# A change to a kernel

A Trainium2 kernel in raw Bass. Each change is traced through the code before it is run; then its result is given, and at the end why.

## The inputs

From the reference program:

~~~python
kernel_name = 'mk_adj_preln_d2_adj_r2_1cca96'
~~~

The reference program's inputs, by name, type and shape:

~~~text
x: float32 [32, 256, 256]
adj: int32 [32, 256, 256]
L0_gnn_W: float32 [256, 256]
L0_gnn_a: float32 [512, 1]
L1_gnn_W1: float32 [256, 512]
L1_gnn_att_src1: float32 [4, 128]
L1_gnn_att_dst1: float32 [4, 128]
L1_gnn_b1: float32 [512]
L1_gnn_W2: float32 [512, 256]
L1_gnn_att_src2: float32 [1, 256]
L1_gnn_att_dst2: float32 [1, 256]
L1_gnn_b2: float32 [256]
~~~

## The kernel

This version passes the check below. Parts that the changes do not touch are left out, as marked.

~~~python
from contextlib import ExitStack
import concourse.bass as bass
from concourse import mybir
ALU = mybir.AluOpType
ACT = mybir.ActivationFunctionType
F32 = mybir.dt.float32
BF16 = mybir.dt.bfloat16
I32 = mybir.dt.int32
P = 128
FAR = float(2 ** 53)
HUGE = 3.0e38
SLOPE = 0.2
EPS = 1e-5
class Graph:
    def __init__(self, pair, offset):
        self.pair, self.offset = pair, offset
        self.side = offset % 2
# ... lines 18 to 23 left out
    def count(self, each=1, part=None):
        part = each if part is None else part
        return self.pair * (2 * each) + (self.offset * each + part)
    def count_side(self, each=16):
        return self.pair * each + (self.offset // 2 + 1) * each
    def exists(self):
        return not isinstance(self.pair, int) or self.offset >= 0
def gat_kernel(nc, x, adj, W0, a0, W1, as1, ad1, b1, W2, as2, ad2, b2, out):
    G, NN, D = x.shape
    H, F = as1.shape
    T = NN // P
    KC = D // P
    assert T == 2 and KC == 2 and F == P and H * F == 512 and G % 2 == 0 and W2.shape[1] == D
# ... lines 37 to 39 left out
    with ExitStack() as ctx:
# ... lines 41 to 48 left out
        w0 = sb("w0", [P, KC, D + 2])
        w1 = sb("w1", [P, KC, H * F])
        w2 = sb("w2", [P, H, D + 2])
        a0_bc = sb("a0_bc", [P, 2, D])
        a1_bc = sb("a1_bc", [P, 2, H * F])
        a2_bc = sb("a2_bc", [P, 2, D])
        wa1 = sb("wa1", [P, KC, 2 * H])
        wa_prod = sb("wa_prod", [P, D])
        b1c = sb("b1c", [P, H])
        b1m1 = sb("b1m1", [P, H])
        b2_bc = sb("b2_bc", [P, D])
        ident = sb("ident", [P, P])
        ident_h = sb("ident_h", [P, P], BF16)
        no_self = sb("no_self", [P, T, NN], BF16)
        neg_half = sb("neg_half", [P, T])
        x_sb = two("x_sb", [P, T, D])
        adj_sb = two("adj_sb", [P, T, NN], I32)
        edges = two("edges", [P, T, NN], BF16)
# ... lines 67 to 71 left out
        h0 = two("h0", [P, T, D])
        h0T = two("h0T", [P, KC, NN])
        neg = two("neg", [P, T, NN], BF16)
        neg1 = two("neg1", [P, T, NN], BF16)
        cols0 = two("cols0", [P, T, 2])
        src0 = two("src0", [P, NN])
        s0 = two("s0", [P, T, NN])
        shift0 = two("shift0", [P, T])
        den0 = two("den0", [P, T])
        rden0 = two("rden0", [P, T])
        p0 = two("p0", [P, T, NN])
        wh = two("wh", [P, T, D])
        pos = two("pos", [P, T, D])
        x1a = two("x1a", [P, T, D])
        x1 = two("x1", [P, T, D])
        stats1 = two("stats1", [P, T, 6])
        mv1 = two("mv1", [P, T, 2])
        veps1 = two("veps1", [P, T])
        rstd1 = two("rstd1", [P, T])
        h1 = two("h1", [P, T, D])
        h1T = two("h1T", [P, KC, NN])
        x1b = two("x1b", [P, T, D])
        cols1 = two("cols1", [P, T, 2 * H])
        xl1 = two("xl1", [P, T, H * F])
        src1 = two("src1", [P, H, NN])
# ... lines 97 to 102 left out
        p1T = two("p1T", [P, H, T * NN])
# ... lines 104 to 106 left out
        xl2 = two("xl2", [P, T, D + 2])
        src2 = two("src2", [P, NN])
        s2 = two("s2", [P, T, NN])
        shift2 = two("shift2", [P, T])
        den2 = two("den2", [P, T])
        rden2 = two("rden2", [P, T])
        p2 = two("p2", [P, T, NN])
        p2T = two("p2T", [P, T * NN])
        y = two("y", [P, T, D])
        tr = [bank("tr0"), bank("tr1")]
        mm = [bank("mm0"), bank("mm1")]
        bc = [bank("bc0"), bank("bc1")]
        ps_w = bank("ps_w")
        ps_c = bank("ps_c")
        wh_bank = [ps_w, ps_c]
        c1_ps = ps_c[:, 512 - 2 * H * T:].rearrange("p (t c) -> p t c", t=T)
        w0_in, w1_in, w2_in = sem("w0_in"), sem("w1_in"), sem("w2_in")
        x_in = [sem("x_in0"), sem("x_in1")]
        adj_in = [sem("adj_in0"), sem("adj_in1")]
        out_done = [sem("out_done0"), sem("out_done1")]
        const_step, const_ready = sem("const_step"), sem("const_ready")
        wa_step, wa0_ready, wa_ready = sem("wa_step"), sem("wa0_ready"), sem("wa_ready")
        edges_ready, stats_step, mv_ready = sem("edges_ready"), sem("stats_step"), sem("mv_ready")
        ln_step, h0_ready = sem("ln_step"), sem("h0_ready")
        h0T_ps, h0T_ready, edgesT_ps, neg_ready = sem("h0T_ps"), sem("h0T_ready"), sem("edgesT_ps"), sem("neg_ready")
        cols0_ready, wh_ps, wh_ready = sem("cols0_ready"), sem("wh_ps"), sem("wh_ready")
        bc0_ps, src0_ready, lk0_done, s0_ready = sem("bc0_ps"), sem("src0_ready"), sem("lk0_done"), sem("s0_ready")
        p0_ready, rden0_ready, neg1_ready = sem("p0_ready"), sem("rden0_ready"), sem("neg1_ready")
        hp_ps, pos_ready, x1a_done, x1_ready = sem("hp_ps"), sem("pos_ready"), sem("x1a_done"), sem("x1_ready")
        stats1_step, mv1_ready, veps1_done, rstd1_ready, h1_ready = (
            sem("stats1_step"), sem("mv1_ready"), sem("veps1_done"), sem("rstd1_ready"), sem("h1_ready"))
        h1T_ps, h1T_ready, x1b_ready = sem("h1T_ps"), sem("h1T_ready"), sem("x1b_ready")
        c1_ps_ready, cols1_ready, xl1_ps, xl1_ready = sem("c1_ps_ready"), sem("cols1_ready"), sem("xl1_ps"), sem("xl1_ready")
        bc1_ps, src1_ready, lk1_done, s1_ready = sem("bc1_ps"), sem("src1_ready"), sem("lk1_done"), sem("s1_ready")
        e1_ready, rden1_ready, p1_ready = sem("e1_ready"), sem("rden1_ready"), sem("p1_ready")
        p1T_ps, p1T_ready, o1_ps, ex_ready, rl_done, h2T_ready = (
            sem("p1T_ps"), sem("p1T_ready"), sem("o1_ps"), sem("ex_ready"), sem("rl_done"), sem("h2T_ready"))
        xl2_ps, xl2_ready = sem("xl2_ps"), sem("xl2_ready")
        bc2_ps, src2_ready, lk2_done, s2_ready = sem("bc2_ps"), sem("src2_ready"), sem("lk2_done"), sem("s2_ready")
        p2_ready, rden2_ready, p2T_ps, p2T_ready = sem("p2_ready"), sem("rden2_ready"), sem("p2T_ps"), sem("p2T_ready")
        o2_ps, y_ready = sem("o2_ps"), sem("y_ready")
        def run(eng, body, between=lambda: None):
            def step(t, pair=0):
                def graph(k):
                    return Graph(pair, k) if 0 <= k < G else None
                body(graph(t), graph(t - 1), graph(t + 1), graph(t + 2))
            step(-2)
            step(-1)
            between()
            for t in (0, 1, 2):
                step(t)
            with eng.Fori(0, (G - 6) // 2) as pair:
                step(3, pair)
                step(4, pair)
            for t in range(G - 3, G + 1):
                step(t)
        held_dve, held_pool = sem("held_dve"), sem("held_pool")
        def hold(eng, signal, value, held):
            eng.wait_ge(signal, value)
            eng.sem_inc(held, 1)
        block = ctx.enter_context(nc.Block())
        @block.sync
        def _(sp):
            def load(g, k):
                sp.dma_start(x_sb[k][:], xv[g]).then_inc(x_in[k], 16)
                sp.dma_start(adj_sb[k][:], adjv[g]).then_inc(adj_in[k], 16)
            load(0, 0)
            sp.dma_start(w0[:, :, 0:D], W0.rearrange("(c p) f -> p c f", p=P)).then_inc(w0_in, 16)
            sp.dma_start(a0_bc[:], a0.rearrange("(s f) o -> o s f", s=2).broadcast_to([P, 2, D])).then_inc(w0_in, 16)
            load(1, 1)
            sp.dma_start(w1[:], W1.rearrange("(c p) f -> p c f", p=P)).then_inc(w1_in, 16)
            sp.dma_start(a1_bc[:, 0, :], as1.rearrange("(o h) f -> o (h f)", o=1).broadcast_to([P, H * F])).then_inc(w1_in, 16)
            sp.dma_start(a1_bc[:, 1, :], ad1.rearrange("(o h) f -> o (h f)", o=1).broadcast_to([P, H * F])).then_inc(w1_in, 16)
            sp.dma_start(w2[:, :, 0:D], W2.rearrange("(h p) f -> p h f", p=P)).then_inc(w2_in, 16)
            sp.dma_start(a2_bc[:, 0, :], as2.broadcast_to([P, D])).then_inc(w2_in, 16)
            sp.dma_start(a2_bc[:, 1, :], ad2.broadcast_to([P, D])).then_inc(w2_in, 16)
            sp.dma_start(b1c[:], b1.rearrange("(h p) -> p h", p=P), allow_slow_non_contiguous=True).then_inc(w2_in, 16)
            sp.dma_start(b2_bc[:], b2.rearrange("(o f) -> o f", o=1).broadcast_to([P, D])).then_inc(w2_in, 16)
            def body(A, C, B, N):
                if C:
                    sp.wait_ge(y_ready, C.count(T))
                    sp.dma_start(outv[C.index()], y[C.side][:]).then_inc(out_done[C.side], 16)
                if B and N and (not isinstance(N.pair, int) or N.offset < G - 1):
                    nxt = B + 2
                    sp.wait_ge(x1a_done, B.count())
                    sp.wait_ge(edges_ready, B.count())
                    sp.dma_start(x_sb[B.side][:], xv[nxt.index()]).then_inc(x_in[B.side], 16)
                    sp.dma_start(adj_sb[B.side][:], adjv[nxt.index()]).then_inc(adj_in[B.side], 16)
            run(sp, body)
            sp.wait_ge(out_done[0], 16 * (G // 2))
            sp.wait_ge(out_done[1], 16 * (G // 2))
        @block.gpsimd
        def _(pool):
            k = 0
            for t_, v in ((ident, 0.0), (ident_h, 0.0), (no_self, 1.0), (neg_half, -0.5)):
                pool.memset(t_[:], v).then_inc(const_step, 1)
            pool.wait_ge(const_step, 4)
            for t_, v in [(ident[:], 1.0), (ident_h[:], 1.0)] + [(no_self[:, t, t * P:(t + 1) * P], 0.0) for t in range(T)]:
                pool.affine_select(out=t_, in_=t_, compare_op=ALU.not_equal, fill=v, base=0,
                                   pattern=[[-1, P]], channel_multiplier=1).then_inc(const_ready, 1)
            def body(A, C, B, N):
                def scale_p(h):
                    pool.wait_ge(rden1_ready, A.count(H, h + 1))
                    pool.tensor_tensor(p1[a][:, h], e1[a][:, h], rden1[a][:, h, :].unsqueeze(2).to_broadcast([P, T, NN]),
                                       ALU.mult).then_inc(p1_ready, 1)
                if N:
                    n = N.side
                    if (N - 2).exists():
                        pool.wait_ge(edgesT_ps, (N - 2).count())
                    hold(pool, adj_in[n], N.count_side(), held_pool)
                    pool.tensor_scalar(edges[n][:], adj_sb[n][:], 0.0, None, ALU.is_gt).then_inc(edges_ready, 1)
# ... lines 218 to 223 stand in the diff
                    pool.tensor_scalar(nmean[n][:], mv[n][:, :, 0], -1.0, None, ALU.mult).then_inc(ln_step, 1)
# ... lines 225 to 234 stand in the diff
                    hold(pool, ln_step, N.count(3), held_pool)
                    for t in range(T):
# ... lines 237 to 251 stand in the diff
                        pool.wait_ge(y_ready, (A - 2).count(T))
                    for t in range(T):
                        pool.tensor_tensor(x1b[a][:, t, :], x1[a][:, t, :], b2_bc[:], ALU.add).then_inc(x1b_ready, 1)
            run(pool, body)
        @block.scalar
        def _(act):
            def body(A, C, B, N):
                if A:
                    a = A.side
                if B:
# ... lines 262 to 275 stand in the diff
                    act.copy(xl1[a][:, t, :], mm[t][:]).then_inc(xl1_ready, 1)
                def xl2_out(t):
                    act.wait_ge(xl2_ps, C.count(T, t + 1))
# ... lines 279 to 355 stand in the diff
            def fold(w, width, w_bc, dst, parts, start):
                n = start
                for c in range(w.shape[1]):
                    for s in range(2):
                        for h in range(parts):
                            cut = slice(h * width, (h + 1) * width)
                            if n:
                                dve.wait_ge(wa_step, n)
                            dve.tensor_tensor_reduce(wa_prod[:, 0:width], w[:, c, cut], w_bc[:, s, cut],
                                                     (1.0, 1.0 - SLOPE)[s], 0.0, ALU.mult, ALU.add,
                                                     dst[:, c, s * parts + h:s * parts + h + 1]).then_inc(wa_step, 1)
                            n += 1
                return n
            dve.wait_ge(w0_in, 32)
            folded = fold(w0, D, a0_bc, w0[:, :, D:], 1, 0)
            def softmax_head(lk_done, s_ready, g, each, first, ps, src, col, s, shift, mask):
                for t in range(T):
                    dve.scalar_tensor_tensor(out=s[:, t, :], in0=ps, scalar=col(t), in1=src,
                                             op0=ALU.add, op1=ALU.max).then_inc(lk_done, 1)
                hold(dve, lk_done, g.count(each, first + T), held_dve)
                for t in range(T):
                    dve.tensor_tensor_reduce(s[:, t, :], s[:, t, :], mask[:, t, :], -1.0, HUGE, ALU.add, ALU.min,
                                             shift(t)).then_inc(s_ready, 1)
            def body(A, C, B, N):
                if A:
                    a = A.side
                if B:
                    b = B.side
                if C:
                    c = C.side
                def head(h):
                    if h % 2 == 0:
                        dve.wait_ge(src1_ready, A.count(2, h // 2 + 1))
                    softmax_head(lk1_done, s1_ready, A, H * T, T * h, bc[1][:, (h % 2) * NN:(h % 2 + 1) * NN],
                                 src1[a][:, h, :], lambda t: cols1[a][:, t, H + h:H + h + 1], s1[a][:, h],
                                 lambda t: shift1[a][:, h, t:t + 1], neg1[a])
                def head_rden(h):
                    dve.wait_ge(e1_ready, A.count(H * T, T * h + 2))
                    dve.reciprocal(rden1[a][:, h, :], den1[a][:, h, :]).then_inc(rden1_ready, 1)
                def elu(h):
                    dve.wait_ge(ex_ready, A.count(H, h + 1))
                    dve.tensor_scalar(rl[a][:, h, :], mm[h % 2][:, 0:NN], b1m1[:, h:h + 1], -1.0,
                                      ALU.add, ALU.max).then_inc(rl_done, 1)
# ... lines 399 to 407 stand in the diff
                    for t in range(T):
                        dve.bn_stats(stats[n][:, t, :], x_sb[n][:, t, :]).then_inc(stats_step, 1)
                    if (N - 2).exists():
                        dve.wait_ge(h0_ready, (N - 2).count(T))
                    hold(dve, stats_step, N.count(T), held_dve)
# ... lines 413 to 452 stand in the diff
                                             in1=x_sb[b][:].rearrange("p t f -> p (t f)"),
                                             op0=ALU.mult, op1=ALU.add).then_inc(x1a_done, 1)
                    dve.wait_ge(x1a_done, B.count())
                    if (B - 2).exists():
                        dve.wait_ge(x1b_ready, (B - 2).count(T))
                    for t in range(T):
                        dve.tensor_tensor(x1[b][:, t, :], x1a[b][:, t, :], pos[b][:, t, :], ALU.add).then_inc(x1_ready, 1)
                    for t in range(T):
                        dve.wait_ge(x1_ready, B.count(T, t + 1))
                        dve.bn_stats(stats1[b][:, t, :], x1[b][:, t, :]).then_inc(stats1_step, 1)
                    hold(dve, stats1_step, B.count(T), held_dve)
# ... lines 464 to 471 stand in the diff
                    for t in range(T):
# ... lines 473 to 479 stand in the diff
                    dve.wait_ge(o2_ps, C.count())
                    if (C - 2).exists():
                        dve.wait_ge(out_done[c], (C - 2).count_side())
                    for t in range(T):
# ... lines 484 to 491 stand in the diff
                n = fold(w1, F, a1_bc, wa1, H, n)
                dve.wait_ge(w2_in, 16 * 5)
                n = fold(w2, D, a2_bc, w2[:, :, D:], 1, n)
                dve.tensor_scalar(b1m1[:], b1c[:], -1.0, None, ALU.add).then_inc(wa_step, 1)
                dve.wait_ge(wa_step, n + 1)
            run(dve, body, late_setup)
        FOLD0 = KC * 2
        FOLD_ALL = FOLD0 + KC * 2 * H + H * 2
        @block.tensor
        def _(pe):
            def turn(dst, src, width=P, eye=None):
                return pe.transpose(dst, src, (ident if eye is None else eye)[:])
            pe.wait_ge(const_ready, 4)
            pe.wait_ge(wa_step, FOLD0)
            def body(A, C, B, N):
                if A:
                    a = A.side
                if C:
# ... lines 510 to 527 stand in the diff
                    pe.wait_ge(p1T_ready, A.count(H, h + 1))
                    if h == 0:
                        pe.wait_ge(xl1_ready, A.count(T))
                    elif h >= 2:
                        pe.wait_ge(h2T_ready, A.count(H, h - 1))
                    for st in range(T):
                        last = pe.matmul(mm[h % 2][:, 0:NN], xl1[a][:, st, h * F:(h + 1) * F],
                                         p1T[a][:, h, st * NN:(st + 1) * NN], start=(st == 0), stop=(st == T - 1))
                    last.then_inc(o1_ps, 1)
                def spread(dst, col):
# ... lines 538 to 550 stand in the diff
                    for cc in range(KC):
                        last = pe.matmul(mm[t][:], h1T[a][:, cc, t * P:(t + 1) * P], w1[:, cc, :],
                                         start=(cc == 0), stop=(cc == KC - 1))
                    last.then_inc(xl1_ps, 1)
                def xl2_tile(t):
                    for h in range(H):
# ... lines 557 to 637 stand in the diff
                        pe.wait_ge(lk0_done, B.count(T))
                    else:
# ... lines 640 to 678 stand in the diff
def kernel(**inputs):
    import numpy as _np
    import concourse.bacc as _bacc
    from concourse import mybir as _mybir
    from concourse.bass_utils import run_bass_kernel_spmd as _run
    nc = _bacc.Bacc("TRN2", target_bir_lowering=False, num_devices=1)
    arrays, args = {}, []
    for name in _INS:
        a = _np.ascontiguousarray(inputs[name])
        arrays[f"in_{name}_dram"] = a
        args.append(nc.dram_tensor(f"in_{name}_dram", a.shape, _mybir.dt.from_np(a.dtype), kind="ExternalInput").ap())
    out = nc.dram_tensor("out_0_dram", inputs['x'].shape, _mybir.dt.float32, kind="ExternalOutput").ap()
    gat_kernel(nc, *args, out)
    r = _run(nc, [arrays], core_ids=[0])
    return r.results[0]["out_0_dram"]
~~~

## The check

Each version is built for the chip and then run in the instruction-level simulator with its race detector on. The run must end, and the outputs must be finite and agree with the reference within bounds. A version can fail by a data race, a semaphore race, a deadlock, NaN or inf, wrong values, a read of memory that it has not written, or a refusal by the build. The simulator fills memory that was never written with NaN and refuses most reads of bytes that still belong to an earlier tile.

## Change 1, to the kernel above

~~~diff
--- before.py
+++ after.py
@@ -218,6 +218,7 @@
                 if A:
                     a = A.side
                     scale_p(0)
+                    scale_p(1)
                 if N:
                     hold(pool, mv_ready, N.count(T), held_pool)
                     pool.tensor_scalar(veps[n][:], mv[n][:, :, 1], EPS, None, ALU.add).then_inc(ln_step, 1)
@@ -225,10 +226,14 @@
                     pool.wait_ge(ln_step, N.count(3, 2))
                     pool.tensor_tensor(rstd[n][:], veps[n][:], neg_half[:], ALU.pow).then_inc(ln_step, 1)
                 if A:
-                    scale_p(1)
-                if A:
                     scale_p(2)
                     scale_p(3)
+                if B:
+                    b = B.side
+                    hold(pool, mv1_ready, B.count(T), held_pool)
+                    pool.tensor_scalar(veps1[b][:], mv1[b][:, :, 1], EPS, None, ALU.add).then_inc(veps1_done, 1)
+                    pool.wait_ge(veps1_done, B.count())
+                    pool.tensor_tensor(rstd1[b][:], veps1[b][:], neg_half[:], ALU.pow).then_inc(rstd1_ready, 1)
                 if N:
                     if (N - 2).exists():
                         pool.wait_ge(h0T_ps, (N - 2).count())
@@ -237,15 +242,10 @@
                         pool.tensor_scalar(h0[n][:, t, :], x_sb[n][:, t, :], nmean[n][:, t:t + 1], rstd[n][:, t:t + 1],
                                            ALU.add, ALU.mult).then_inc(h0_ready, 1)
                 if B:
-                    b = B.side
                     if C:
                         pool.wait_ge(s2_ready, C.count(T))
                     pool.wait_ge(neg_ready, B.count())
                     pool.tensor_tensor(neg1[b][:], neg[b][:], no_self[:], ALU.mult).then_inc(neg1_ready, 1)
-                    hold(pool, mv1_ready, B.count(T), held_pool)
-                    pool.tensor_scalar(veps1[b][:], mv1[b][:, :, 1], EPS, None, ALU.add).then_inc(veps1_done, 1)
-                    pool.wait_ge(veps1_done, B.count())
-                    pool.tensor_tensor(rstd1[b][:], veps1[b][:], neg_half[:], ALU.pow).then_inc(rstd1_ready, 1)
                 if A:
                     pool.wait_ge(w2_in, 16 * 5)
                     if (A - 2).exists():
@@ -262,14 +262,16 @@
                     b = B.side
                 if C:
                     c = C.side
+                if N:
+                    n = N.side
                 def exps(h):
                     for t in range(T):
                         act.wait_ge(s1_ready, A.count(H * T, T * h + t + 1))
                         act.activation(e1[a][:, h, t, :], s1[a][:, h, t, :], ACT.Exp, bias=shift1[a][:, h, t:t + 1],
                                        scale=-1.0, accum_out=den1[a][:, h, t:t + 1]).then_inc(e1_ready, 1)
-                def scaled_src(k):
-                    act.wait_ge(bc1_ps, A.count(2, k + 1))
-                    act.mul(src1[a][:, 2 * k:2 * k + 2, :].rearrange("p h n -> p (h n)"), bc[1][:],
+                def scaled_src(g, k):
+                    act.wait_ge(bc1_ps, g.count(2, k + 1))
+                    act.mul(src1[g.side][:, 2 * k:2 * k + 2, :].rearrange("p h n -> p (h n)"), bc[1][:],
                             SLOPE).then_inc(src1_ready, 1)
                 def xl1_out(t):
                     act.wait_ge(xl1_ps, A.count(T, t + 1))
@@ -279,77 +281,74 @@
                     act.copy(xl2[c][:, t, :], mm[t][:, 0:D + 2]).then_inc(xl2_ready, 1)
                 def head_T(h):
                     act.wait_ge(p1T_ps, A.count(H, h + 1))
-                    act.copy(p1T[a][:, h, :], tr[h == 1][:]).then_inc(p1T_ready, 1)
+                    act.copy(p1T[a][:, h, :], tr[h % 2][:]).then_inc(p1T_ready, 1)
                 def head_exp(h):
                     act.wait_ge(o1_ps, A.count(H, h + 1))
                     act.activation(ex[a][:, h, :], mm[h % 2][:, 0:NN], ACT.Exp, bias=b1c[:, h:h + 1]).then_inc(ex_ready, 1)
-                if A:
-                    act.wait_ge(h1T_ps, A.count())
-                    act.activation(h1T[a][:].rearrange("p c n -> p (c n)"), tr[0][:], ACT.Relu).then_inc(h1T_ready, 1)
-                if B:
-                    act.wait_ge(h0T_ps, B.count())
-                    act.activation(h0T[b][:].rearrange("p c n -> p (c n)"), tr[1][:], ACT.Relu).then_inc(h0T_ready, 1)
-                    if (B - 2).exists():
-                        act.wait_ge(neg1_ready, (B - 2).count())
-                    act.wait_ge(edgesT_ps, B.count())
-                    act.activation(neg[b][:].rearrange("p t n -> p (t n)"), tr[0][:].bitcast(BF16)[:, 0:T * NN],
-                                   ACT.Copy, bias=-FAR, scale=FAR).then_inc(neg_ready, 1)
-                if A:
-                    scaled_src(0)
-                    exps(0)
-                if C:
-                    xl2_out(0)
-                if B:
-                    act.wait_ge(bc0_ps, B.count())
-                    act.mul(src0[b][:], bc[0][:, 0:NN], SLOPE).then_inc(src0_ready, 1)
-                if A:
-                    exps(1)
-                if C:
-                    xl2_out(1)
-                if A:
-                    scaled_src(1)
                 if B:
                     for t in range(T):
                         act.wait_ge(s0_ready, B.count(T, t + 1))
                         act.activation(p0[b][:, t, :], s0[b][:, t, :], ACT.Exp, bias=shift0[b][:, t:t + 1], scale=-1.0,
                                        accum_out=den0[b][:, t:t + 1]).then_inc(p0_ready, 1)
-                if A:
-                    xl1_out(0)
-                    head_T(0)
+                if C:
+                    xl2_out(0)
+                if A:
+                    exps(0)
                 if B:
                     act.wait_ge(rden0_ready, B.count())
                     for t in range(T):
                         act.activation(wh[b][:, t, :], wh_bank[t][:, 0:D], ACT.Copy,
                                        scale=rden0[b][:, t:t + 1]).then_inc(wh_ready, 1)
-                if A:
-                    exps(2)
-                    xl1_out(1)
-                if C:
-                    act.wait_ge(bc2_ps, C.count())
-                    act.mul(src2[c][:], bc[0][:, 0:NN], SLOPE).then_inc(src2_ready, 1)
-                if A:
-                    head_T(1)
+                if C:
+                    xl2_out(1)
+                if A:
+                    exps(1)
+                    xl1_out(0)
+                    scaled_src(A, 1)
                 if B:
                     act.wait_ge(hp_ps, B.count())
                     act.activation(pos[b][:].rearrange("p t f -> p (t f)"), ps_w[:], ACT.Relu,
                                    scale=1.0 - SLOPE).then_inc(pos_ready, 1)
+                if A:
+                    head_T(0)
+                    exps(2)
+                    xl1_out(1)
+                    head_T(1)
+                    head_exp(0)
+                    exps(3)
+                    head_T(2)
+                if C:
+                    act.wait_ge(bc2_ps, C.count())
+                    act.mul(src2[c][:], bc[0][:, 0:NN], SLOPE).then_inc(src2_ready, 1)
+                if A:
+                    head_exp(1)
+                if B:
+                    act.wait_ge(h1T_ps, B.count())
+                    act.activation(h1T[b][:].rearrange("p c n -> p (c n)"), tr[0][:], ACT.Relu).then_inc(h1T_ready, 1)
+                if A:
+                    head_T(3)
+                    head_exp(2)
                 if C:
                     for t in range(T):
                         act.wait_ge(s2_ready, C.count(T, t + 1))
                         act.activation(p2[c][:, t, :], s2[c][:, t, :], ACT.Exp, bias=shift2[c][:, t:t + 1], scale=-1.0,
                                        accum_out=den2[c][:, t:t + 1]).then_inc(p2_ready, 1)
-                if A:
-                    head_exp(0)
-                    exps(3)
-                    head_T(2)
-                    head_exp(1)
-                if C:
                     act.wait_ge(p2T_ps, C.count())
                     act.copy(p2T[c][:], tr[1][:]).then_inc(p2T_ready, 1)
                 if A:
-                    head_exp(2)
-                    head_T(3)
                     head_exp(3)
+                if B:
+                    scaled_src(B, 0)
+                if N:
+                    act.wait_ge(h0T_ps, N.count())
+                    act.activation(h0T[n][:].rearrange("p c n -> p (c n)"), tr[0][:], ACT.Relu).then_inc(h0T_ready, 1)
+                    if (N - 2).exists():
+                        act.wait_ge(neg1_ready, (N - 2).count())
+                    act.wait_ge(edgesT_ps, N.count())
+                    act.activation(neg[n][:].rearrange("p t n -> p (t n)"), tr[1][:].bitcast(BF16)[:, 0:T * NN],
+                                   ACT.Copy, bias=-FAR, scale=FAR).then_inc(neg_ready, 1)
+                    act.wait_ge(bc0_ps, N.count())
+                    act.mul(src0[n][:], bc[0][:, 0:NN], SLOPE).then_inc(src0_ready, 1)
             run(act, body)
         @block.vector
         def _(dve):
@@ -399,9 +398,20 @@
                     dve.wait_ge(rl_done, A.count(H, h + 1))
                     dve.scalar_tensor_tensor(out=h2T[a][:, h, :], in0=ex[a][:, h, :], scalar=1.0, in1=rl[a][:, h, :],
                                              op0=ALU.min, op1=ALU.add).then_inc(h2T_ready, 1)
-                if A:
-                    dve.wait_ge(c1_ps_ready, A.count())
-                    dve.tensor_copy(cols1[a][:], c1_ps).then_inc(cols1_ready, 1)
+                if B:
+                    dve.wait_ge(src0_ready, B.count())
+                    dve.wait_ge(neg_ready, B.count())
+                    softmax_head(lk0_done, s0_ready, B, T, 0, bc[0][:, 0:NN], src0[b][:],
+                                 lambda t: cols0[b][:, t, 1:2], s0[b], lambda t: shift0[b][:, t:t + 1], neg[b])
+                if A:
+                    dve.wait_ge(neg1_ready, A.count())
+                    head(0)
+                if B:
+                    dve.wait_ge(p0_ready, B.count(T))
+                    dve.reciprocal(rden0[b][:], den0[b][:]).then_inc(rden0_ready, 1)
+                if A:
+                    head(1)
+                    head_rden(0)
                 if N:
                     n = N.side
                     dve.wait_ge(x_in[n], N.count_side())
@@ -413,40 +423,8 @@
                     for t in range(T):
                         dve.bn_aggr(mv[n][:, t, :], stats[n][:, t, :]).then_inc(mv_ready, 1)
                 if A:
-                    dve.wait_ge(cols1_ready, A.count())
-                    dve.wait_ge(neg1_ready, A.count())
-                    head(0)
-                if B:
-                    dve.wait_ge(wh_ps, B.count(T))
-                    for t in range(T):
-                        dve.tensor_copy(cols0[b][:, t, :], wh_bank[t][:, D:D + 2]).then_inc(cols0_ready, 1)
-                if A:
-                    head(1)
-                    head_rden(0)
-                if B:
-                    dve.wait_ge(src0_ready, B.count())
-                    dve.wait_ge(neg_ready, B.count())
-                    dve.wait_ge(cols0_ready, B.count(T))
-                    softmax_head(lk0_done, s0_ready, B, T, 0, bc[0][:, 0:NN], src0[b][:],
-                                 lambda t: cols0[b][:, t, 1:2], s0[b], lambda t: shift0[b][:, t:t + 1], neg[b])
-                if A:
                     head_rden(1)
                     head(2)
-                if B:
-                    dve.wait_ge(p0_ready, B.count(T))
-                    dve.reciprocal(rden0[b][:], den0[b][:]).then_inc(rden0_ready, 1)
-                if C:
-                    dve.wait_ge(src2_ready, C.count())
-                    softmax_head(lk2_done, s2_ready, C, T, 0, bc[0][:, 0:NN], src2[c][:],
-                                 lambda t: xl2[c][:, t, D + 1:D + 2], s2[c], lambda t: shift2[c][:, t:t + 1], neg1[c])
-                if A:
-                    head_rden(2)
-                    head(3)
-                if C:
-                    dve.wait_ge(p2_ready, C.count(T))
-                    dve.reciprocal(rden2[c][:], den2[c][:]).then_inc(rden2_ready, 1)
-                if A:
-                    head_rden(3)
                 if B:
                     dve.wait_ge(pos_ready, B.count())
                     dve.scalar_tensor_tensor(out=x1a[b][:].rearrange("p t f -> p (t f)"), in0=ps_w[:], scalar=SLOPE,
@@ -464,8 +442,9 @@
                     for t in range(T):
                         dve.bn_aggr(mv1[b][:, t, :], stats1[b][:, t, :]).then_inc(mv1_ready, 1)
                 if A:
+                    head_rden(2)
+                    head(3)
                     elu(0)
-                    elu(1)
                 if B:
                     dve.wait_ge(rstd1_ready, B.count())
                     dve.wait_ge(mv1_ready, B.count(T))
@@ -473,7 +452,22 @@
                         dve.tensor_scalar(h1[b][:, t, :], x1[b][:, t, :], mv1[b][:, t, 0:1], rstd1[b][:, t:t + 1],
                                           ALU.subtract, ALU.mult).then_inc(h1_ready, 1)
                 if A:
+                    head_rden(3)
+                if C:
+                    dve.wait_ge(src2_ready, C.count())
+                    softmax_head(lk2_done, s2_ready, C, T, 0, bc[0][:, 0:NN], src2[c][:],
+                                 lambda t: xl2[c][:, t, D + 1:D + 2], s2[c], lambda t: shift2[c][:, t:t + 1], neg1[c])
+                if A:
+                    elu(1)
+                if B:
+                    dve.wait_ge(c1_ps_ready, B.count())
+                    dve.tensor_copy(cols1[b][:], c1_ps).then_inc(cols1_ready, 1)
+                if C:
+                    dve.wait_ge(p2_ready, C.count(T))
+                    dve.reciprocal(rden2[c][:], den2[c][:]).then_inc(rden2_ready, 1)
+                if A:
                     elu(2)
+                    elu(3)
                 if C:
                     dve.wait_ge(rden2_ready, C.count())
                     dve.wait_ge(x1b_ready, C.count(T))
@@ -484,8 +478,10 @@
                         dve.scalar_tensor_tensor(out=y[c][:, t, :], in0=ps_c[:, t * D:(t + 1) * D],
                                                  scalar=rden2[c][:, t:t + 1], in1=x1b[c][:, t, :],
                                                  op0=ALU.mult, op1=ALU.add).then_inc(y_ready, 1)
-                if A:
-                    elu(3)
+                if N:
+                    dve.wait_ge(wh_ps, N.count(T))
+                    for t in range(T):
+                        dve.tensor_copy(cols0[n][:, t, :], wh_bank[t][:, D:D + 2]).then_inc(cols0_ready, 1)
             def late_setup():
                 n = folded
                 dve.wait_ge(w1_in, 48)
@@ -510,18 +506,19 @@
                     c = C.side
                 if B:
                     b = B.side
+                if N:
+                    n = N.side
                 def head_turn(h):
-                    to = tr[h == 1]
                     pe.wait_ge(p1_ready, A.count(H, h + 1))
-                    if h == 0 and B:
-                        pe.wait_ge(neg_ready, B.count())
-                    elif h == 1 and not B:
-                        pe.wait_ge(p2T_ready, (A - 2).count())
-                    elif h >= 2:
-                        pe.wait_ge(p1T_ready, A.count(H, (1, 3)[h - 2]))
+                    if h == 0:
+                        pe.wait_ge(*((h0T_ready, B.count()) if B else (h1T_ready, A.count())))
+                    elif h == 1:
+                        pe.wait_ge(*((neg_ready, B.count()) if B else (p2T_ready, (A - 2).count())))
+                    else:
+                        pe.wait_ge(p1T_ready, A.count(H, h - 1))
                     for st in range(T):
                         for t in range(T):
-                            last = turn(to[:, st * NN + t * P:st * NN + (t + 1) * P],
+                            last = turn(tr[h % 2][:, st * NN + t * P:st * NN + (t + 1) * P],
                                         p1[a][:, h, t, st * P:(st + 1) * P])
                     last.then_inc(p1T_ps, 1)
                 def head_out(h):
@@ -538,13 +535,14 @@
                     for t in range(T):
                         last = turn(dst[:, t * P:(t + 1) * P], col(t).to_broadcast([P, P]))
                     return last
-                def spread_heads(k):
+                def spread_heads(g, k):
                     for i in range(2):
-                        last = spread(bc[1][:, i * NN:(i + 1) * NN], lambda t: cols1[a][:, t, 2 * k + i:2 * k + i + 1])
+                        last = spread(bc[1][:, i * NN:(i + 1) * NN],
+                                      lambda t: cols1[g.side][:, t, 2 * k + i:2 * k + i + 1])
                     last.then_inc(bc1_ps, 1)
                 def wh_tile(t):
                     for cc in range(KC):
-                        last = pe.matmul(wh_bank[t][:, 0:D + 2], h0T[b][:, cc, t * P:(t + 1) * P], w0[:, cc, :],
+                        last = pe.matmul(wh_bank[t][:, 0:D + 2], h0T[n][:, cc, t * P:(t + 1) * P], w0[:, cc, :],
                                          start=(cc == 0), stop=(cc == KC - 1))
                     last.then_inc(wh_ps, 1)
                 def xl1_tile(t):
@@ -557,81 +555,32 @@
                         last = pe.matmul(mm[t][:, 0:D + 2], h2T[c][:, h, t * P:(t + 1) * P], w2[:, h, :],
                                          start=(h == 0), stop=(h == H - 1))
                     last.then_inc(xl2_ps, 1)
-                if A:
-                    pe.wait_ge(h1_ready, A.count(T))
-                    if (A - 1).exists():
-                        pe.wait_ge(p1T_ready, (A - 1).count(H))
-                    else:
-                        pe.wait_ge(neg_ready, A.count())
-                    for cc in range(KC):
-                        for t in range(T):
-                            last = turn(tr[0][:, cc * NN + t * P:cc * NN + (t + 1) * P], h1[a][:, t, cc * P:(cc + 1) * P])
-                    last.then_inc(h1T_ps, 1)
-                if B:
-                    pe.wait_ge(h0_ready, B.count(T))
-                    if (B - 3).exists():
-                        pe.wait_ge(p2T_ready, (B - 3).count())
-                    elif (B - 2).exists():
-                        pe.wait_ge(p1T_ready, (B - 2).count(H))
-                    elif (B - 1).exists():
-                        pe.wait_ge(h0T_ready, (B - 1).count())
-                    for cc in range(KC):
-                        for t in range(T):
-                            last = turn(tr[1][:, cc * NN + t * P:cc * NN + (t + 1) * P], h0[b][:, t, cc * P:(cc + 1) * P])
-                    last.then_inc(h0T_ps, 1)
-                if A:
-                    pe.wait_ge(h1T_ready, A.count())
-                    pe.wait_ge(wa_step, FOLD_ALL)
-                    if (A - 2).exists():
-                        pe.wait_ge(y_ready, (A - 2).count(T))
-                    else:
-                        pe.wait_ge(wh_ready, A.count(T))
-                    for t in range(T):
-                        for cc in range(KC):
-                            last = pe.matmul(c1_ps[:, t, :], h1T[a][:, cc, t * P:(t + 1) * P], wa1[:, cc, :],
-                                             start=(cc == 0), stop=(cc == KC - 1))
-                    last.then_inc(c1_ps_ready, 1)
-                if B:
-                    pe.wait_ge(edges_ready, B.count())
-                    trh = tr[0][:].bitcast(BF16)
-                    for jt in range(T):
-                        for it in range(T):
-                            last = turn(trh[:, jt * NN + it * P:jt * NN + (it + 1) * P],
-                                        edges[b][:, it, :].rearrange("p (q t) -> p t q", t=T)[:, jt, :], eye=ident_h)
-                    last.then_inc(edgesT_ps, 1)
-                    pe.wait_ge(h0T_ready, B.count())
-                    if (B - 1).exists():
-                        pe.wait_ge(x1a_done, (B - 1).count())
-                    wh_tile(0)
-                if A:
-                    pe.wait_ge(cols1_ready, A.count())
-                    if (A - 1).exists():
-                        pe.wait_ge(lk1_done, (A - 1).count(H * T))
-                    spread_heads(0)
-                if B:
-                    wh_tile(1)
                 if C:
                     pe.wait_ge(h2T_ready, C.count(H))
                     xl2_tile(0)
-                if B:
-                    pe.wait_ge(cols0_ready, B.count(T))
-                    if (B - 3).exists():
-                        pe.wait_ge(lk2_done, (B - 3).count(T))
-                    elif (B - 1).exists():
-                        pe.wait_ge(lk0_done, (B - 1).count(T))
-                    spread(bc[0], lambda t: cols0[b][:, t, 0:1]).then_inc(bc0_ps, 1)
-                if C:
                     xl2_tile(1)
                 if A:
-                    pe.wait_ge(lk1_done, A.count(H * T, 2 * T))
-                    spread_heads(1)
+                    pe.wait_ge(h1T_ready, A.count())
                     if C:
                         pe.wait_ge(xl2_ready, C.count(T, 1))
                     xl1_tile(0)
+                    pe.wait_ge(lk1_done, A.count(H * T, 2 * T))
+                    spread_heads(A, 1)
+                if B:
+                    pe.wait_ge(wh_ready, B.count(T))
+                    for it in range(T):
+                        for jt in range(T):
+                            last = pe.matmul(ps_w[:, it * D:(it + 1) * D], p0[b][:, jt, it * P:(it + 1) * P],
+                                             wh[b][:, jt, :], start=(jt == 0), stop=(jt == T - 1))
+                    last.then_inc(hp_ps, 1)
+                if A:
                     head_turn(0)
                     if C:
                         pe.wait_ge(xl2_ready, C.count(T))
                     xl1_tile(1)
+                    head_turn(1)
+                    head_out(0)
+                    head_turn(2)
                 if C:
                     pe.wait_ge(xl2_ready, C.count(T))
                     if B:
@@ -640,39 +589,87 @@
                         pe.wait_ge(lk2_done, (C - 1).count(T))
                     spread(bc[0], lambda t: xl2[c][:, t, D:D + 1]).then_inc(bc2_ps, 1)
                 if A:
-                    head_turn(1)
-                if B:
-                    pe.wait_ge(wh_ready, B.count(T))
-                    for it in range(T):
-                        for jt in range(T):
-                            last = pe.matmul(ps_w[:, it * D:(it + 1) * D], p0[b][:, jt, it * P:(it + 1) * P],
-                                             wh[b][:, jt, :], start=(jt == 0), stop=(jt == T - 1))
-                    last.then_inc(hp_ps, 1)
-                if A:
-                    head_out(0)
-                    head_turn(2)
                     head_out(1)
+                if B:
+                    pe.wait_ge(h1_ready, B.count(T))
+                    if A:
+                        pe.wait_ge(p1T_ready, A.count(H, 3))
+                    else:
+                        pe.wait_ge(h0T_ready, B.count())
+                    for cc in range(KC):
+                        for t in range(T):
+                            last = turn(tr[0][:, cc * NN + t * P:cc * NN + (t + 1) * P], h1[b][:, t, cc * P:(cc + 1) * P])
+                    last.then_inc(h1T_ps, 1)
+                if A:
+                    head_turn(3)
+                    head_out(2)
+                if B:
+                    pe.wait_ge(h1T_ready, B.count())
+                    pe.wait_ge(wa_step, FOLD_ALL)
+                    for t in range(T):
+                        for cc in range(KC):
+                            last = pe.matmul(c1_ps[:, t, :], h1T[b][:, cc, t * P:(t + 1) * P], wa1[:, cc, :],
+                                             start=(cc == 0), stop=(cc == KC - 1))
+                    last.then_inc(c1_ps_ready, 1)
                 if C:
                     pe.wait_ge(p2_ready, C.count(T))
-                    pe.wait_ge(p1T_ready, A.count(H, 2) if A else C.count(H))
+                    pe.wait_ge(*((p1T_ready, A.count(H)) if A else (p2T_ready, (C - 1).count())))
                     for st in range(T):
                         for t in range(T):
                             last = turn(tr[1][:, st * NN + t * P:st * NN + (t + 1) * P], p2[c][:, t, st * P:(st + 1) * P])
                     last.then_inc(p2T_ps, 1)
                 if A:
-                    head_out(2)
-                    head_turn(3)
+                    head_out(3)
+                if B:
+                    pe.wait_ge(cols1_ready, B.count())
+                    if A:
+                        pe.wait_ge(lk1_done, A.count(H * T))
+                    spread_heads(B, 0)
+                if N:
+                    pe.wait_ge(h0_ready, N.count(T))
+                    if B:
+                        pe.wait_ge(h1T_ready, B.count())
+                    for cc in range(KC):
+                        for t in range(T):
+                            last = turn(tr[0][:, cc * NN + t * P:cc * NN + (t + 1) * P], h0[n][:, t, cc * P:(cc + 1) * P])
+                    last.then_inc(h0T_ps, 1)
                 if C:
                     pe.wait_ge(p2T_ready, C.count())
-                    if not A:
-                        pe.wait_ge(y_ready, (C - 1).count(T))
+                    pe.wait_ge(*((cols1_ready, B.count()) if B else (y_ready, (C - 1).count(T))))
                     for t in range(T):
                         for st in range(T):
                             last = pe.matmul(ps_c[:, t * D:(t + 1) * D], p2T[c][:, st * NN + t * P:st * NN + (t + 1) * P],
                                              xl2[c][:, st, 0:D], start=(st == 0), stop=(st == T - 1))
                     last.then_inc(o2_ps, 1)
-                if A:
-                    head_out(3)
+                if N:
+                    pe.wait_ge(edges_ready, N.count())
+                    if C:
+                        pe.wait_ge(p2T_ready, C.count())
+                    elif A:
+                        pe.wait_ge(p1T_ready, A.count(H))
+                    elif B:
+                        pe.wait_ge(neg_ready, B.count())
+                    trh = tr[1][:].bitcast(BF16)
+                    for jt in range(T):
+                        for it in range(T):
+                            last = turn(trh[:, jt * NN + it * P:jt * NN + (it + 1) * P],
+                                        edges[n][:, it, :].rearrange("p (q t) -> p t q", t=T)[:, jt, :], eye=ident_h)
+                    last.then_inc(edgesT_ps, 1)
+                    pe.wait_ge(h0T_ready, N.count())
+                    if B:
+                        pe.wait_ge(x1a_done, B.count())
+                    wh_tile(0)
+                    if C:
+                        pe.wait_ge(y_ready, C.count(T))
+                    elif B:
+                        pe.wait_ge(cols1_ready, B.count())
+                    wh_tile(1)
+                    pe.wait_ge(cols0_ready, N.count(T))
+                    if C:
+                        pe.wait_ge(lk2_done, C.count(T))
+                    elif B:
+                        pe.wait_ge(lk0_done, B.count(T))
+                    spread(bc[0], lambda t: cols0[n][:, t, 0:1]).then_inc(bc0_ps, 1)
             run(pe, body)
 _INS = ['x', 'adj', 'L0_gnn_W', 'L0_gnn_a', 'L1_gnn_W1', 'L1_gnn_att_src1', 'L1_gnn_att_dst1', 'L1_gnn_b1',
         'L1_gnn_W2', 'L1_gnn_att_src2', 'L1_gnn_att_dst2', 'L1_gnn_b2']
~~~

### Trace

1. The hunks, in order.
 - Pool: `scale_p(1)` moves ahead of the `veps[n]` work. The `veps1`/`rstd1` block for B moves to just after `scale_p(3)` and ahead of `h0`.
 - ACT: `scaled_src(g, k)` takes a graph, and `head_T` reads `tr[h % 2]`. `h1T` moves from A to B (tr[0]). `h0T` (tr[0]), `neg` (tr[1]) and `src0` (bc[0]) move from B to N. The rest is reordered.
 - DVE: the `cols1` copy moves from A to B and the `cols0` copy from B to N. Head, rden, layer-norm and elu work is reordered.
 - PE: the transposes of h1 and the c1 matmuls (ps_c columns 496 to 511) move to B. The h0 and edges transposes, `wh_tile` and `spread` into bc[0] move to N. `spread_heads(B, 0)` moves to B. The bank waits are rewritten.

2. Step numbering. `body(graph(t), graph(t - 1), graph(t + 1), graph(t + 2))` binds to `body(A, C, B, N)`.
 - Step -2 has only N=0.
 - Step -1 has B=0 and N=1.
 - Step 0 has A=0, B=1, N=2.
 - Step 1 adds C=0.
 - `run` calls `step(-2)`, `step(-1)`, then `between()`, then steps 0, 1, 2. DVE passes `late_setup` as `between`.

3. Step -2.
 - PE waits `h0_ready` 2 and turns h0 into tr[0]. ACT writes `h0T`.
 - PE waits `edges_ready` 1 and turns edges into tr[1]. No earlier user of tr[1] exists, so none of the A/B/C branches applies.
 - `wh_tile(0)` follows `h0T_ready` 1, and `wh_tile(1)` needs no earlier reader.
 - DVE waits `wh_ps` 2 and copies `cols0`. PE waits `cols0_ready` 2 and spreads into bc[0]. ACT's `src0` waits `bc0_ps` 1.
 - PE's gate, `pe.wait_ge(wa_step, FOLD0)` with FOLD0 = 2*2 = 4, is met by the early `fold(w0, ...)`: KC*2*1 = 4 increments.
 - Step -2 runs through.

4. Step -1, B=0, first half.
 - DVE waits `src0_ready` 1 and `neg_ready` 1 and runs `softmax_head`. Does it lack the old `cols0_ready` wait? `src0` follows `bc0_ps`, which follows PE's `cols0_ready` wait for 2, so the chain orders the columns. That closes.
 - ACT writes p0, DVE writes rden0, ACT writes wh, PE computes hp into ps_w, and ACT writes pos.
 - Does hp overwrite ps_w while wh is being read? PE waits `wh_ready` B.count(T) = 2 first. That closes.
 - DVE then runs the N=1 statistics, x1a, x1 and mv1.
 - Pool has no A here, so nothing blocks it ahead of `hold(pool, mv1_ready, 2, ...)`, and `rstd1_ready` reaches 1. DVE writes h1.

5. Step -1, the h1T and c1 part.
 - PE waits `h1_ready` 2 and, with no A, `h0T_ready` 1, then turns h1 into tr[0]. ACT copies `h1T`.
 - PE next has `pe.wait_ge(h1T_ready, 1)` and `pe.wait_ge(wa_step, FOLD_ALL)`.
 - With KC=2, H=4: FOLD_ALL = 4 + 2*2*4 + 4*2 = 28.
 - Who raises `wa_step` from 4 to 28? The printed increments sit in `fold` and in the final `b1m1` instruction of `late_setup`. The early call gives 4. `n = fold(w1, F, a1_bc, wa1, H, n)` gives 2*2*4 = 16 and `n = fold(w2, ...)` gives 4*2*1 = 8, both inside `late_setup`. The value 28 therefore needs DVE to have entered `late_setup`.

6. Does DVE enter `late_setup` without needing PE to pass that wait?
 - `late_setup` is `between`, so it follows the whole of DVE's `step(-1)`.
 - That step now contains, under `if B:`, `dve.wait_ge(c1_ps_ready, B.count())`. With pair=0, offset=0 and each=1, that is `c1_ps_ready >= 1`.
 - The only increment of `c1_ps_ready` is `last.then_inc(c1_ps_ready, 1)` on the c1 matmuls, which sit behind PE's `wa_step >= 28`.
 - So DVE waits for PE at c1 and PE waits for DVE's folds, which stand later in DVE's own stream. The sequencer reads an engine's stream in order, so DVE cannot skip ahead to `late_setup`.
 - In the old text both sides stood under `if A:`, first reached at step 0, after `late_setup`. Moving them to B brings them into step -1 while `run(dve, body, late_setup)` stays as it was. The cycle closes on every schedule.

7. Could another engine break it? ACT does no fold. Pool's printed memsets and affine selects raise `const_step` and `const_ready`, not `wa_step`. SP's loads raise `w1_in` and `w2_in`, which only release waits inside `late_setup`. Nothing printed raises `wa_step` elsewhere.

8. Step 0 for completeness, A=0, B=1.
 - Pool's order is `scale_p(2)`, `scale_p(3)`, then the `rstd1` block for B. `scale_p(3)` waits `rden1_ready >= 4`.
 - DVE's order is `head_rden(2)`, `head(3)`, `elu(0)`, then `dve.wait_ge(rstd1_ready, B.count())` = 2, and only afterwards `head_rden(3)`, which supplies the fourth `rden1_ready`.
 - Before that point `rden1_ready` is 3 and `rstd1_ready` is 1 (graph 0, from step -1).
 - Pool waits for the fourth reciprocal and DVE waits for Pool's second rstd1. This is a second, independent cycle, later than the first.

9. Could a race be met before the stall, within steps -2 and -1?
 - tr[0]: the h1 turn follows `h0T_ready` 1, so ACT has read h0 out.
 - ps_c: by the time c1 would write, `cols0_ready` 2 and `wh_ready` 2 have been waited for by PE, so both readers of wh_bank[1] are done.
 - ps_w: hp has the same cover.
 - bc[0]: PE would reuse it for N=1 only after `lk0_done`, and it stalls before that.
 - The moved operands keep their engines and memories. Pool's new positions touch SBUF only, as the Trainium skill's PSUM page requires.
 - Nothing earlier than the stall is found.

10. Weighing. The `wa_step`/`c1_ps_ready` cycle between PE and DVE at step -1 is certain and is met first, and the `rden1_ready`/`rstd1_ready` cycle between Pool and DVE at step 0 would stop the run even without it. No race or NaN precedes them in the printed lines. The forecast is a deadlock in the prologue, before any output row is written.

Verdict before the run: it deadlocks (chance of passing: 2 in 100).

### Result

The version deadlocked.

~~~text
DeadlockException: Deadlock detected!
simulate(): machine quiescent with 46 timeline(s) still parked — deadlock:
  core 0 I-1203: parked on SemWait { wait: SyncWait { sync_type: semaphore, id: 145, ant_name: Some("c1_ps_ready"), wait_mode: sem_ge_imm, wait_value: Some(1), wait_reg: None }, receive_overhead_ns: 7 }
  core 0 I-202: parked on SemWait { wait: SyncWait { sync_type: semaphore, id: 154, ant_name: Some("rden1_ready"), wait_mode: sem_ge_imm, wait_value: Some(1), wait_reg: None }, receive_overhead_ns: 35 }
  core 0 I-2172: parked on SemWait { wait: SyncWait { sync_type: semaphore, id: 111, ant_name: Some("wa_step"), wait_mode: sem_ge_imm, wait_value: Some(28), wait_reg: None }, receive_overhead_ns: 29 }
[cut]
~~~

## Trying a fix

Steps 5 and 6 found it: `c1_ps_ready` >= 1 is DVE's wait at B=0, and `wa_step` >= 28 is PE's, with the folds still queued behind DVE's wait. `rden1_ready` >= 1 is only `scale_p(0)` starved. Step 8's cycle must go too, by splitting `scale_p(2)` from `scale_p(3)`.

~~~diff
--- before.py
+++ after.py
@@ -152,6 +152,6 @@
                 body(graph(t), graph(t - 1), graph(t + 1), graph(t + 2))
             step(-2)
+            between()
             step(-1)
-            between()
             for t in (0, 1, 2):
                 step(t)
@@ -228,5 +228,4 @@
                 if A:
                     scale_p(2)
-                    scale_p(3)
                 if B:
                     b = B.side
@@ -235,4 +234,6 @@
                     pool.wait_ge(veps1_done, B.count())
                     pool.tensor_tensor(rstd1[b][:], veps1[b][:], neg_half[:], ALU.pow).then_inc(rstd1_ready, 1)
+                if A:
+                    scale_p(3)
                 if N:
                     if (N - 2).exists():
~~~

The folds now precede step -1 and need only SP's loads, so 28 is reached. In step 0 `scale_p(2)` needs `head_rden(2)`, which DVE issues after `mv1`; then `rstd1` frees h1 and `head_rden(3)`, which frees `scale_p(3)`. Counts and storage stay unchanged. Following the printed waits through a full step and the epilogue shows no further cycle. The remaining risk is a race in the many rewritten bank waits or in left-out lines. Chance of passing: 87 in 100.

The patched version passed the check.

The pass confirms that with both changes the setup count is supplied and the pipeline runs to its end; neither change was tested alone, nor the patched version on a chip. It cures the fault and changes two orders: DVE's step -1 now stands behind the folds, and `scale_p(3)` behind `rstd1`. Calling `late_setup()` before `run` would also supply the count. "need only SP's loads" is false: DVE's step -2, which waits for `wh_ps`, comes first.

## Why change 1 failed

The rule comes from the code: each engine runs its own stream in order, and a wait holds everything behind it, including the producer that the wait needs. Before the change `head_rden(3)` also stood ahead of DVE's `rstd1_ready` wait, so Pool's order was harmless. The Trainium skill's hang page lists unsatisfiable semaphore waits as a cause of hangs, so a chip would hang too (not run).

The trace in hindsight. The forecast was right, and by the right cause: steps 5 and 6 decided it. Step 8's second cycle is real in the printed code, but the failing run stopped before reaching it and no run showed it alone; the patched version removes it together with the first. Step 9's finding of no earlier race fits the result. One phrase of step 7 is false: `w2_in` does not release only waits inside `late_setup`, since Pool's body also has `pool.wait_ge(w2_in, 16 * 5)` under `if A:`. That wait raises no `wa_step`, so the step's conclusion stands.

To carry over. When work moves in an engine's stream, check for each wait, those on one-time setup counts included, that the instructions which supply its count do not stand behind a wait that can end only after this one has passed, directly or through other engines.
